# Re-timing of the TensorE and VectorE per-pair schedules: placement of the projection, back-half and token stages among the eight scan groups

A Trainium2 kernel in raw Bass, reviewed for correctness before it was run.

## The reference

~~~python
import numpy as np
import jax
import jax.numpy as jnp
def _softmax(x, axis=-1):
    return jax.nn.softmax(x, axis=axis)
def _gelu(x):
    return jax.nn.gelu(x, approximate=True)
def _silu(x):
    return jax.nn.silu(x)
def _sigmoid(x):
    return jax.nn.sigmoid(x)
def _layernorm(x, axis=-1, eps=1e-05):
    m = jnp.mean(x, axis=axis, keepdims=True)
    v = jnp.var(x, axis=axis, keepdims=True)
    return (x - m) / jnp.sqrt(v + eps)
def _scatter_add(tgt, idx, src, axis=0):
    return tgt.at[idx].add(src)
def _segment_sum(src, seg, n):
    return jax.ops.segment_sum(src, seg, n)
kernel_name = 'mk_vit_tower_cls_d1_tok_img768_r4_c4f0d3'
def setup_inputs(seed: int=0):
    np.random.seed(seed)
    _w = jnp.asarray
    def _rec_inputs():
        import jax
        import jax.numpy as jnp
        _rk = jax.random.key(seed)
        x = -0.000147625 + 0.999875 * jax.random.normal(jax.random.fold_in(_rk, 1), (64, 3, 224, 224), jnp.float32)
        cls_tok = 0.02 * jax.random.normal(jax.random.fold_in(_rk, 5), (1, 1, 192), jnp.float32)
        return (x, cls_tok)
    x, cls_tok = _rec_inputs()
    def _L0_tok_setup():
        import jax, jax.numpy as jnp
        import numpy as np
        B, NM, EMB, P, HP = (64, 3, 192, 16, 14)
        T = HP * HP
        SEQ = T + 1
        RANK = 64
        NEW_EMB = EMB
        LN_EPS = 1e-05
        key = jax.random.key(seed)
        ks = jax.random.split(key, 8)
        scale = EMB ** (-0.5)
        x = jax.random.normal(ks[0], (B, 3, HP * P, HP * P), jnp.float32)
        conv_w = 0.02 * jax.random.normal(ks[1], (NM, EMB, 3 * P * P), jnp.float32)
        class_emb = 0.02 * jax.random.normal(ks[2], (NM, EMB), jnp.float32)
        pos_emb = 0.02 * jax.random.normal(ks[3], (NM, SEQ, EMB), jnp.float32)
        M_diag = jnp.ones((NM * EMB,), jnp.float32) / NM
        M_a = 0.1 * scale * jax.random.normal(ks[4], (NM * EMB, RANK), jnp.float32) / RANK
        M_b = 0.1 * scale * jax.random.normal(ks[5], (RANK, NEW_EMB), jnp.float32) / RANK
        ln_w = jnp.ones((NEW_EMB,), jnp.float32)
        ln_b = jnp.zeros((NEW_EMB,), jnp.float32)
        return dict(x=x, conv_w=conv_w, class_emb=class_emb, pos_emb=pos_emb, M_diag=M_diag, M_a=M_a, M_b=M_b, ln_w=ln_w, ln_b=ln_b)
    _L0_tok_all = _L0_tok_setup()
    _L0_tok_in = {k: v for k, v in _L0_tok_all.items() if k in ('conv_w', 'class_emb', 'pos_emb', 'M_diag', 'M_a', 'M_b', 'ln_w', 'ln_b')}
    del _L0_tok_all
    def _L0_attn_setup():
        import jax, jax.numpy as jnp
        import numpy as np
        from jax import lax
        B_SZ, L, D, N, R = (1, 1024, 192, 16, 48)
        def _soft_clamp(x, lo=0.0001, hi=10.0):
            center = (hi + lo) / 2.0
            half_range = (hi - lo) / 2.0
            return center + half_range * jnp.tanh((x - center) / half_range)
        key = jax.random.key(seed)
        ks = jax.random.split(key, 6)
        x = jax.random.normal(ks[0], (B_SZ, L, D), jnp.float32)
        A_log = jnp.log(jnp.broadcast_to(jnp.arange(1, N + 1, dtype=jnp.float32), (D, N)))
        D_param = jnp.ones((D,), jnp.float32)
        W_bc = jax.random.normal(ks[1], (D, 2 * N), jnp.float32) / np.sqrt(D).astype(np.float32)
        W_dt = jax.random.normal(ks[2], (D, R), jnp.float32) / np.sqrt(D).astype(np.float32)
        W_dtp = jax.random.normal(ks[3], (R, D), jnp.float32) / np.sqrt(R).astype(np.float32)
        dt = jax.random.uniform(ks[4], (D,), jnp.float32, 0.001, 0.1)
        dt = jnp.clip(dt, 0.0001)
        b_dt = dt + jnp.log(-jnp.expm1(-dt))
        rms_scale = jnp.ones((D,), jnp.float32)
        return {'x': x, 'A_log': A_log, 'D_param': D_param, 'W_bc': W_bc, 'W_dt': W_dt, 'W_dtp': W_dtp, 'b_dt': b_dt, 'rms_scale': rms_scale}
    _L0_attn_all = _L0_attn_setup()
    _L0_attn_in = {k: v for k, v in _L0_attn_all.items() if k in ('A_log', 'D_param', 'W_bc', 'W_dt', 'W_dtp', 'b_dt', 'rms_scale')}
    del _L0_attn_all
    def _L0_ffn_setup():
        import jax, jax.numpy as jnp
        import numpy as np
        H = 192
        R = 64
        E = 8
        B, S = (8, 512)
        key = jax.random.key(seed)
        ks = jax.random.split(key, 10)
        s_in = 1.0 / np.sqrt(H)
        s_r = 1.0 / np.sqrt(R)
        return {'x': jax.random.normal(ks[0], (B, S, H), dtype=jnp.float32), 'enc_w': jax.random.uniform(ks[1], (H, R), jnp.float32, -s_in, s_in), 'enc_b': jax.random.uniform(ks[2], (R,), jnp.float32, -s_in, s_in), 'sw_w': jax.random.uniform(ks[3], (R, E), jnp.float32, -s_r, s_r), 'sw_b': jax.random.uniform(ks[4], (E,), jnp.float32, -s_r, s_r), 'w1': jax.random.uniform(ks[5], (E, H, R), jnp.float32, -s_in, s_in), 'b1': jax.random.uniform(ks[6], (E, R), jnp.float32, -s_in, s_in), 'w2': jax.random.uniform(ks[7], (E, R, H), jnp.float32, -s_r, s_r), 'b2': jax.random.uniform(ks[8], (E, H), jnp.float32, -s_r, s_r)}
    _L0_ffn_all = _L0_ffn_setup()
    _L0_ffn_in = {k: v for k, v in _L0_ffn_all.items() if k in ('enc_w', 'enc_b', 'sw_w', 'sw_b', 'w1', 'b1', 'w2', 'b2')}
    del _L0_ffn_all
    return {'x': x, 'cls_tok': cls_tok, 'L0_tok_conv_w': _L0_tok_in['conv_w'], 'L0_tok_class_emb': _L0_tok_in['class_emb'], 'L0_tok_pos_emb': _L0_tok_in['pos_emb'], 'L0_tok_M_diag': _L0_tok_in['M_diag'], 'L0_tok_M_a': _L0_tok_in['M_a'], 'L0_tok_M_b': _L0_tok_in['M_b'], 'L0_tok_ln_w': _L0_tok_in['ln_w'], 'L0_tok_ln_b': _L0_tok_in['ln_b'], 'L0_attn_A_log': _L0_attn_in['A_log'], 'L0_attn_D_param': _L0_attn_in['D_param'], 'L0_attn_W_bc': _L0_attn_in['W_bc'], 'L0_attn_W_dt': _L0_attn_in['W_dt'], 'L0_attn_W_dtp': _L0_attn_in['W_dtp'], 'L0_attn_b_dt': _L0_attn_in['b_dt'], 'L0_attn_rms_scale': _L0_attn_in['rms_scale'], 'L0_ffn_enc_w': _L0_ffn_in['enc_w'], 'L0_ffn_enc_b': _L0_ffn_in['enc_b'], 'L0_ffn_sw_w': _L0_ffn_in['sw_w'], 'L0_ffn_sw_b': _L0_ffn_in['sw_b'], 'L0_ffn_w1': _L0_ffn_in['w1'], 'L0_ffn_b1': _L0_ffn_in['b1'], 'L0_ffn_w2': _L0_ffn_in['w2'], 'L0_ffn_b2': _L0_ffn_in['b2']}
def reference(x, cls_tok, L0_tok_conv_w, L0_tok_class_emb, L0_tok_pos_emb, L0_tok_M_diag, L0_tok_M_a, L0_tok_M_b, L0_tok_ln_w, L0_tok_ln_b, L0_attn_A_log, L0_attn_D_param, L0_attn_W_bc, L0_attn_W_dt, L0_attn_W_dtp, L0_attn_b_dt, L0_attn_rms_scale, L0_ffn_enc_w, L0_ffn_enc_b, L0_ffn_sw_w, L0_ffn_sw_b, L0_ffn_w1, L0_ffn_b1, L0_ffn_w2, L0_ffn_b2):
    import jax
    import jax.numpy as jnp
    def _L0_tok_ref(x, conv_w, class_emb, pos_emb, M_diag, M_a, M_b, ln_w, ln_b):
        import jax, jax.numpy as jnp
        import numpy as np
        B, NM, EMB, P, HP = (64, 3, 192, 16, 14)
        T = HP * HP
        SEQ = T + 1
        RANK = 64
        NEW_EMB = EMB
        LN_EPS = 1e-05
        b = x.shape[0]
        patches = x.reshape(b, 3, HP, P, HP, P).transpose(0, 2, 4, 1, 3, 5).reshape(b, T, 3 * P * P)
        feats = jnp.einsum('btp,mep->btme', patches, conv_w)
        cls = jnp.broadcast_to(class_emb[None, None], (b, 1, NM, EMB))
        feats = jnp.concatenate([cls, feats], axis=1)
        feats = feats + pos_emb.transpose(1, 0, 2)[None]
        diag_part = jnp.einsum('bsme,me->bse', feats, M_diag.reshape(NM, EMB))
        flat = feats.reshape(b, SEQ, NM * EMB)
        low_rank = flat @ M_a @ M_b
        y = diag_part + low_rank
        mu = y.mean(-1, keepdims=True)
        var = y.var(-1, keepdims=True)
        y = (y - mu) * jax.lax.rsqrt(var + LN_EPS) * ln_w + ln_b
        return y
    def _L0_attn_ref(x, A_log, D_param, W_bc, W_dt, W_dtp, b_dt, rms_scale):
        import jax, jax.numpy as jnp
        import numpy as np
        from jax import lax
        B_SZ, L, D, N, R = (1, 1024, 192, 16, 48)
        def _soft_clamp(x, lo=0.0001, hi=10.0):
            center = (hi + lo) / 2.0
            half_range = (hi - lo) / 2.0
            return center + half_range * jnp.tanh((x - center) / half_range)
        n = A_log.shape[1]
        A = -jnp.exp(A_log)
        bc = x @ W_bc
        B_sel, C_sel = (bc[..., :n], bc[..., n:])
        delta = jax.nn.softplus(x @ W_dt @ W_dtp + b_dt)
        delta = delta * lax.rsqrt(jnp.mean(delta * delta, axis=-1, keepdims=True) + 1e-06) * rms_scale
        delta = _soft_clamp(delta, 0.0001, 10.0)
        dE = delta[..., None]
        half = 0.5 * dE * A
        denom = 1.0 - half
        A_bar = (1.0 + half) / denom
        B_bar = jnp.sqrt(dE) * B_sel[:, :, None, :] / denom
        x_prev = jnp.concatenate([jnp.zeros_like(x[:, :1]), x[:, :-1]], axis=1)
        x_in = 0.5 * (x + x_prev)
        Bx = B_bar * x_in[..., None]
        def op(left, right):
            a_l, b_l = left
            a_r, b_r = right
            return (a_r * a_l, a_r * b_l + b_r)
        _, all_h = lax.associative_scan(op, (A_bar, Bx), axis=1)
        y = jnp.sum(C_sel[:, :, None, :] * all_h, axis=-1)
        return y + D_param * x
    def _L0_ffn_ref(x, enc_w, enc_b, sw_w, sw_b, w1, b1, w2, b2):
        import jax, jax.numpy as jnp
        import numpy as np
        H = 192
        R = 64
        E = 8
        B, S = (8, 512)
        b, s, d = x.shape
        xt = x.reshape(-1, d)
        x_enc = xt @ enc_w + enc_b
        route_prob = jax.nn.softmax(x_enc @ sw_w + sw_b, axis=-1)
        route_prob_max = jnp.max(route_prob, axis=-1)
        routes = jnp.argmax(route_prob, axis=-1)
        onehot = jax.nn.one_hot(routes, E, dtype=xt.dtype)
        h = jnp.einsum('td,edr->ter', xt, w1) + b1[None]
        h = jax.nn.gelu(h, approximate=False)
        h = h * onehot[..., None]
        out = jnp.einsum('ter,erd->td', h, w2) + onehot @ b2
        out = out * route_prob_max[:, None]
        return out.reshape(b, s, d)
    h = _L0_tok_ref(x, L0_tok_conv_w, L0_tok_class_emb, L0_tok_pos_emb, L0_tok_M_diag, L0_tok_M_a, L0_tok_M_b, L0_tok_ln_w, L0_tok_ln_b)
    h = jnp.concatenate([jnp.broadcast_to(cls_tok, (h.shape[0], 1, h.shape[2])), h], axis=1)
    h = h + _L0_attn_ref(_layernorm(h, axis=-1), L0_attn_A_log, L0_attn_D_param, L0_attn_W_bc, L0_attn_W_dt, L0_attn_W_dtp, L0_attn_b_dt, L0_attn_rms_scale)
    h = h + _L0_ffn_ref(_layernorm(h, axis=-1), L0_ffn_enc_w, L0_ffn_enc_b, L0_ffn_sw_w, L0_ffn_sw_b, L0_ffn_w1, L0_ffn_b1, L0_ffn_w2, L0_ffn_b2)
    return h
_drawn_inputs = setup_inputs
def setup_inputs(seed=0):
    import zlib
    import numpy as np
    out = dict(_drawn_inputs(seed))
    spreads = {'L0_tok_M_diag': (0.3333333432674408, 0.2),
     'L0_tok_ln_w': (1.0, 0.2),
     'L0_tok_ln_b': (0.0, 0.1),
     'L0_attn_D_param': (1.0, 0.2),
     'L0_attn_rms_scale': (1.0, 0.6)}
    factors = {'L0_tok_M_a': 64.0,
     'L0_tok_M_b': 64.0,
     'L0_ffn_enc_w': 3.352,
     'L0_ffn_enc_b': 8.0,
     'L0_ffn_sw_w': 3.322,
     'L0_ffn_sw_b': 5.948,
     'L0_ffn_w1': 3.504,
     'L0_ffn_b1': 8.0,
     'L0_ffn_w2': 3.295,
     'L0_ffn_b2': 8.0}
    for name, (base, spread) in spreads.items():
        noise = np.random.default_rng([zlib.crc32(name.encode()), seed]).standard_normal(out[name].shape)
        drawn = base * np.exp(spread * noise) if base else spread * noise
        out[name] = jnp.asarray(drawn.astype(out[name].dtype))
    for name, factor in factors.items():
        out[name] = (out[name] * factor).astype(out[name].dtype)
    return out
~~~

## The kernel before

This version passed the check below.

Parts that the change does not touch are left out, as marked.

~~~python
import math
import concourse.bass as bass
from concourse import mybir
from contextlib import ExitStack
FP32 = mybir.dt.float32
BF16 = mybir.dt.bfloat16
ALU = mybir.AluOpType
ACT = mybir.ActivationFunctionType
AXIS = mybir.AxisListType
B, CH, IMG = 64, 3, 224
P, HP = 16, 14
D, N, R, NM = 192, 16, 48, 3
RANK, E, ER = 64, 8, 64
SEQ = HP * HP + 2
HT = SEQ // 2
PAIRS = B // 2
T = 2
DB = 64
K3 = D // DB
W = D + 2 * N
SEG = SEQ + 1
G = N // 2
BW = K3 * SEG
GW = 2 * BW
PH = P // 2
KR = CH * P
KP = 64 + KR
HC = E * ER // 128
MC = 2 * NM
LN_EPS = 1e-5
RMS_EPS = 1e-6
CLAMP_MID = (10.0 + 0.0001) / 2.0
CLAMP_HALF = (10.0 - 0.0001) / 2.0
MASK = float(2.0 ** 60)
ZEROS_LOADS = 5
ZEROS_FIRST = 12
ZEROS_ALL = ZEROS_FIRST + 2
FOLD_MIXED = 3 + MC
FOLD_SPREAD = FOLD_MIXED + 14
FOLD_ALL = FOLD_SPREAD + 6
# ... lines 41 to 49 left out
def build_program(nc, x, cls_tok, conv_w, class_emb, pos_emb, M_diag, M_a, M_b, ln_w, ln_b, A_log, D_param,
# ... lines 51 to 53 left out
    with ctx:
        def sb(name, shape, dt=FP32):
            return ctx.enter_context(nc.sbuf_tensor(name, shape, dt))
        def pb(name, shape, dt=FP32):
            return ctx.enter_context(nc.psum_tensor(name, shape, dt))
        def signal(name, steps):
            return Signal(ctx.enter_context(nc.semaphore(name)), steps)
# ... lines 61 to 226 left out
        SETUP_LOADS = []
# ... lines 228 to 355 left out
        def _(act):
# ... lines 357 to 417 left out
            def route_exp(p):
                act.wait_ge(*route_dve.at(p))
                nc.scalar.activation(er[:, :, :], lg[:, :, :], ACT.Exp).then_inc(route_act.sem, 1)
            def hidden(p, c, t):
                act.wait_ge(*hid_pe.at(p, T * c + t + 1))
                nc.scalar.activation(hid[:, c, t * SEQ:(t + 1) * SEQ], back_ps[:, t, 0:SEQ], ACT.Gelu,
                                     bias=b1_s[:, c:c + 1]).then_inc(hid_act.sem, 1)
            def iteration(q):
                scan, front, tok, back = (alive(q + o) for o in (0, 1, 2, -1))
                nc.scalar.preload_act_table_set("natural_log_exp_and_others")
                if front:
                    softplus(q + 1)
                if back:
                    rstd(q - 1, h2_dve, mv3, rs3, h2_rstd)
                if front:
                    rms(q + 1)
                nc.scalar.preload_act_table_set("gelu_and_others")
                if front:
                    clamp(q + 1)
                if back:
                    x2T_copy(q - 1)
                if tok:
                    rstd(q + 2, tok_stats, mv1, rs1, tok_rstd)
                if front:
                    lnd_copy(q + 1)
                if back:
                    route_exp(q - 1)
                if tok:
                    rstd(q + 2, h_ready, mv2, rs2, h_rstd)
                nc.scalar.preload_act_table_set("gelu_and_others")
                for g in range(G):
                    if front:
                        decays(q + 1, g)
                    if back:
                        hidden(q - 1, g // T, g % T)
                    if tok and g == 5:
                        xnT_copy(q + 2)
            for q in (-2, -1, 0, 1):
# ... lines 456 to 462 left out
        def _(pe):
# ... lines 464 to 466 left out
            for k in range(MC):
                last = nc.tensor.transpose(front_ps[0:RANK, k // 4, (k % 4) * 96:(k % 4 + 1) * 96], ma_s[:, k, :],
                                           idn[0:96, 0:96])
            last.then_inc(fold_pe.sem, 1)
            pe.wait_ge(fold_dve.sem, 3)
            for k in range(MC):
                bank = back_ps[:, k // 2, :] if k < 4 else b_ps[:, 0, :]
                last = nc.tensor.matmul(bank[0:96, (k % 2) * D:(k % 2 + 1) * D], maT[:, k, :], mb_s,
                                        start=True, stop=True)
            last.then_inc(fold_pe.sem, 1)
            pe.wait_ge(fold_dve.sem, FOLD_MIXED)
            pixels = conv_s.rearrange("p k (r x) -> p k x r", x=P)
            for px in range(P):
                half, col = px // PH, px % PH
                for k in range(MC):
                    last = nc.tensor.matmul(fold_banks[col // 2][64 * half:64 * half + KR, (col % 2) * D:(col % 2 + 1) * D],
                                            pixels[:, k, px, :], m_full[:, k, :], start=k == 0, stop=k == MC - 1)
            for jk in range(2 * MC):
                bank = (back_ps[:, 0, :], back_ps[:, 1, :], b_ps[:, 0, :])[jk // 4]
                last = nc.tensor.transpose(bank[0:96, (jk % 4) * HT:(jk % 4 + 1) * HT],
                                           pos_s[:, jk // MC, (jk % MC) * 96:(jk % MC + 1) * 96], idn[0:HT, 0:HT])
            for c, (w, cols) in enumerate(((wdt_s, R), (enc_s, ER))):
                nc.tensor.transpose(b_ps[0:cols, 1, c * D:c * D + 128], w[:, 0, :], idn[:, :])
                last = nc.tensor.transpose(b_ps[0:cols, 1, c * D + 128:(c + 1) * D], w[0:DB, 1, :], idn[0:DB, 0:DB])
            last.then_inc(fold_pe.sem, 1)
            pe.wait_ge(fold_dve.sem, FOLD_SPREAD)
            for j in range(2):
# ... lines 494 to 504 left out
            def tokens(p, m):
# ... lines 506 to 510 left out
                for px in range(PH):
                    pixels = x_img[:, t, j * HT * P:(j + 1) * HT * P].rearrange("p (s x) -> p x s", x=P)
                    last = nc.tensor.matmul(front_ps[0:HT, t, j * D:(j + 1) * D], pixels[:, px, :], w_eff[:, px, :],
                                            start=px == 0, stop=px == PH - 1)
                last.then_inc(tokens_pe.sem, 1)
            def to_channels(src, dst, done):
                for k in range(K3):
                    for j in range(2):
                        col = j * T * D + k * 128
                        last = nc.tensor.transpose(dst[:, k // 2, (k % 2) * SEQ + j * HT:(k % 2) * SEQ + (j + 1) * HT],
                                                   src[:, col:col + 128], idn[0:HT, 0:HT])
                    if k:
                        last.then_inc(done.sem, 1)
            def xn_transpose(p):
                pe.wait_ge(*xn_ready.at(p))
                if not first(p):
                    pe.wait_ge(*lnd_act.at(p - 1))
                to_channels(xn, front_ps, xnT_pe)
            def project(p, m):
                if m == 0:
                    pe.wait_ge(*xnT_act.at(p))
                t, j = m // 2, m % 2
                rows, cols = slice(t * DB, (t + 1) * DB), slice(1 + j * HT, 1 + (j + 1) * HT)
                for k in range(K3):
                    last = nc.tensor.matmul(front_ps[0:HT, t, j * W:(j + 1) * W], xnT[rows, k, cols], wp[rows, k, :],
                                            start=k == 0, stop=k == K3 - 1)
                last.then_inc(proj_pe.sem, 1)
            def bc_transpose(p):
                pe.wait_ge(*proj_dve.at(p))
                if alive(p + 1):
                    pe.wait_ge(*tok_stats.at(p + 1, 1))
                for j in range(2):
                    for k in range(3):
                        last = nc.tensor.transpose(front_bf[0:96, k * 256 + j * 100:k * 256 + j * 100 + HT],
                                                   split[:, j, k, :, :].rearrange("p s n -> p (s n)"), idb[0:HT, 0:HT])
                last.then_inc(bc_pe.sem, 1)
            def lnd_transpose(p):
                pe.wait_ge(*clamp_act.at(p))
                pe.wait_ge(*bc_dve.at(p))
                to_channels(lnd, front_ps, lnd_pe)
            def dot_fill(q, par):
                pe.wait_ge(*bc_dve.at(q))
                nc.tensor.matmul(b_ps[:, 0, 0:SEG], dpick[:, :], qT[:, par, 0:SEG], start=True, stop=True) \
                    .then_inc(dot_pe.sem, 1)
            def group_fill(bank, rows, g, par):
                for u in range(2):
                    last = nc.tensor.matmul(bank[:, u * SEG:(u + 1) * SEG], pick[:, 2 * g + u, :], rows[:, par, 0:SEG],
                                            start=True, stop=True)
                return last
            def b_fill(q, g, par):
                if g == 0:
                    pe.wait_ge(*acc_dve.at(q))
                elif g >= 2:
                    pe.wait_ge(*v_dve.at(q, g - 1))
                group_fill(b_ps[:, g % 2, :], bT, g, par).then_inc(b_pe.sem, 1)
            def c_fill(q, g, par):
                if not (first(q) and g < 2):
                    pe.wait_ge(*p_dve.at(q, g - 1))
                group_fill(c_ps[:, g % 2, :], cT, g, par).then_inc(c_pe.sem, 1)
            def y_transpose(p, par):
                pe.wait_ge(*y_pool.at(p))
                if not first(p):
                    pe.wait_ge(*out_dve.at(p - 1))
                for j in range(2):
                    for k in range(K3):
                        last = nc.tensor.transpose(back_ps[0:HT, j, k * 128:(k + 1) * 128],
                                                   acc[:, par, k * SEG + 1 + j * HT:k * SEG + 1 + (j + 1) * HT], idn[:, :])
                    last.then_inc(yT_pe.sem, 1)
            def x2_transpose(p):
                pe.wait_ge(*x2_dve.at(p))
                to_channels(x2, back_ps, x2T_pe)
            def logits(p):
                pe.wait_ge(*x2T_act.at(p))
                for m in range(4):
                    rows, cols = slice((m // 2) * DB, (m // 2 + 1) * DB), slice((m % 2) * HT, (m % 2 + 1) * HT)
                    for k in range(K3):
                        last = nc.tensor.matmul(back_ps[0:HT, m // 2, (m % 2) * E:(m % 2 + 1) * E], x2T[rows, k, cols], wr[rows, k, :],
                                                start=k == 0, stop=k == K3 - 1)
                last.then_inc(logit_pe.sem, 1)
            def onehot_transpose(p):
                pe.wait_ge(*route_dve.at(p))
                for m in range(4):
                    last = nc.tensor.transpose(back_ps[0:E, 1, m * HT:(m + 1) * HT], oh[:, m, :], idn[0:HT, 0:HT])
                last.then_inc(onehot_pe.sem, 1)
            def hidden(p, c):
                cols = slice(c * 128, (c + 1) * 128)
                for t in range(T):
                    if c == 0:
                        pe.wait_ge(*onehot_dve.at(p))
                    else:
                        pe.wait_ge(*hid_act.at(p, T * (c - 1) + t + 1))
                    o, rows = back_ps[:, t, 0:SEQ], slice(t * DB, (t + 1) * DB)
                    for k in range(K3):
                        nc.tensor.matmul(o, w1_s[rows, k, cols], x2T[rows, k, :], start=k == 0, stop=False)
                    rows = slice(t * DB, t * DB + E)
                    nc.tensor.matmul(o, emask[rows, cols], miss[rows, :], start=False, stop=True) \
                        .then_inc(hid_pe.sem, 1)
            def experts(p, m):
                if m == 0:
                    pe.wait_ge(*hid_act.at(p))
                o = back_ps[0:HT, m // 2, (m % 2) * D:(m % 2 + 1) * D]
                cols = slice(m * HT, (m + 1) * HT)
                for c in range(HC):
                    nc.tensor.matmul(o, hid[:, c, cols], w2_s[:, c, :], start=c == 0, stop=False)
                last = nc.tensor.matmul(o, ohT[:, cols], b2_s[:, :], start=False, stop=True)
                if m % 2:
                    last.then_inc(ffn_pe.sem, 1)
            def iteration(q, par):
                scan, front, tok, back, last = (alive(q + o) for o in (0, 1, 2, -1, -2))
                def fills(g):
                    if scan and g + 2 < G:
                        b_fill(q, g + 2, par)
                    if scan and g + 1 < G:
                        c_fill(q, g + 1, par)
                fills(0)
                if front:
                    project(q + 1, 0)
                    project(q + 1, 1)
                    project(q + 1, 2)
                    project(q + 1, 3)
                fills(1)
                if last:
                    for m in range(4):
                        experts(q - 2, m)
                fills(2)
                if back:
                    y_transpose(q - 1, 1 - par)
                if tok:
                    tokens(q + 2, 0)
                    tokens(q + 2, 1)
                fills(3)
                if tok:
                    tokens(q + 2, 2)
                    tokens(q + 2, 3)
                if back:
                    x2_transpose(q - 1)
                fills(4)
                if back:
                    logits(q - 1)
                if front:
                    bc_transpose(q + 1)
                    lnd_transpose(q + 1)
                fills(5)
                if back:
                    onehot_transpose(q - 1)
                    hidden(q - 1, 0)
                fills(6)
                if front:
                    dot_fill(q + 1, 1 - par)
                if back:
                    hidden(q - 1, 1)
                if tok:
                    xn_transpose(q + 2)
                if front:
                    b_fill(q + 1, 0, 1 - par)
                    b_fill(q + 1, 1, 1 - par)
                    c_fill(q + 1, 0, 1 - par)
                if back:
                    hidden(q - 1, 2)
                    hidden(q - 1, 3)
            for q in (-2, -1, 0, 1):
                iteration(q, q % 2)
            with pe.Fori(0, (PAIRS - 4) // 2) as i:
                iteration(i * 2 + 2, 0)
                iteration(i * 2 + 3, 1)
            for q in range(PAIRS - 2, PAIRS + 2):
                iteration(q, q % 2)
        @block.vector
        def _(dve):
            v = nc.vector
            dve.wait_ge(weights_in.sem, SETUP_LOADS[0])
            dve.wait_ge(zeros_set.sem, ZEROS_FIRST)
            v.memset(eps[:, 0:1], LN_EPS).then_inc(consts_set.sem, 1)
            v.memset(eps[:, 1:2], RMS_EPS).then_inc(consts_set.sem, 1)
            v.memset(eps[:, 2:3], -CLAMP_MID / CLAMP_HALF).then_inc(consts_set.sem, 1)
            v.memset(eps[:, 3:4], CLAMP_MID).then_inc(consts_set.sem, 1)
            v.tensor_copy(idb[:, :], idn[:, :]).then_inc(consts_set.sem, 1)
            v.tensor_tensor(pos_s[:, 0, :], pos_s[:, 0, :], cls_s, ALU.add).then_inc(fold_dve.sem, 1)
            dve.wait_ge(fold_pe.sem, 1)
            v.tensor_copy(maT[:, 0:4, :], front_ps[0:RANK, 0, 0:4 * 96].rearrange("p (k n) -> p k n", k=4)) \
                .then_inc(fold_dve.sem, 1)
            v.tensor_copy(maT[:, 4:6, :], front_ps[0:RANK, 1, 0:2 * 96].rearrange("p (k n) -> p k n", k=2)) \
                .then_inc(fold_dve.sem, 1)
            dve.wait_ge(fold_pe.sem, 2)
            for k in range(MC):
                bank = back_ps[:, k // 2, :] if k < 4 else b_ps[:, 0, :]
                v.scalar_tensor_tensor(m_full[:, k, :], eyes[:, k % 2, :], md_s[:, k:k + 1],
                                       bank[0:96, (k % 2) * D:(k % 2 + 1) * D], ALU.mult, ALU.add) \
                    .then_inc(fold_dve.sem, 1)
            dve.wait_ge(fold_pe.sem, 3)
            for b, bank in enumerate(fold_banks):
                for rows in (slice(0, KR), slice(64, KP)):
                    v.tensor_copy(w_eff[rows, 2 * b:2 * b + 2, :],
                                  bank[rows, 0:2 * D].rearrange("p (k n) -> p k n", k=2)).then_inc(fold_dve.sem, 1)
            flat = posT.rearrange("p j k t -> p (j k t)")
            for b, bank in enumerate((back_ps[:, 0, :], back_ps[:, 1, :], b_ps[:, 0, :])):
                v.tensor_copy(flat[:, b * 4 * HT:(b + 1) * 4 * HT], bank[0:96, 0:4 * HT]).then_inc(fold_dve.sem, 1)
            v.tensor_copy(wdtT, b_ps[0:R, 1, 0:D]).then_inc(fold_dve.sem, 1)
            v.tensor_copy(encT, b_ps[0:ER, 1, D:2 * D]).then_inc(fold_dve.sem, 1)
            v.tensor_copy(encb_r, encb_s.broadcast_to([ER, HT])).then_inc(fold_dve.sem, 1)
            dve.wait_ge(fold_pe.sem, 4)
            v.tensor_copy(wp[:, 0:2, 0:D], front_ps[:, 0, 0:2 * D].rearrange("p (k n) -> p k n", k=2)) \
                .then_inc(fold_dve.sem, 1)
            v.tensor_copy(wp[:, 2, 0:D], front_ps[:, 1, 0:D]).then_inc(fold_dve.sem, 1)
            v.tensor_copy(wr[:, :, :], back_ps[:, 1, 0:K3 * E].rearrange("p (k e) -> p k e", k=K3)) \
                .then_inc(fold_dve.sem, 1)
            v.tensor_tensor(br_t[:, :], swb_s, b_ps[0:HT, 0, 0:E], ALU.add).then_inc(fold_dve.sem, 1)
            v.tensor_copy(tok_bias[:, :, :], back_ps[0:HT, 0, 0:2 * D].rearrange("p (j d) -> p j d", j=2)) \
                .then_inc(fold_dve.sem, 1)
            v.tensor_scalar(a_bias[:, :, :], alog_s, -0.5, 0.5 * math.log(2.0), ALU.mult, ALU.add) \
                .then_inc(fold_dve.sem, 1)
            dve.wait_ge(fold_dve.sem, FOLD_ALL)
            dve.wait_ge(zeros_set.sem, ZEROS_ALL)
            def over_tiles(t, width):
                return t.unsqueeze(1).broadcast_to([HT, 4, width])
            def statistics(p, src, six, mv, done, base):
                for m in range(4):
                    v.bn_stats(six[:, m, :], tile(src[:, :], m)).then_inc(done.sem, 1)
                dve.wait_ge(*done.at(p, base + 4))
                v.tensor_copy(six_count[:, :], six[:, :, 0]).then_inc(done.sem, 1)
                for m in range(4):
                    v.bn_aggr(mv[:, m, :], six[:, m, :]).then_inc(done.sem, 1)
            def normalise(dst, src, mv, rs, done):
                for m in range(4):
                    v.tensor_scalar(tile(dst[:, :], m), tile(src[:, :], m), mv[:, m, 0:1], rs[:, 1, m:m + 1],
                                    ALU.subtract, ALU.mult).then_inc(done.sem, 1)
            def tok_1(p):
                dve.wait_ge(*tokens_pe.at(p))
                v.tensor_tensor(by_image(y_tok[:, :]),
                                front_ps[0:HT, :, 0:2 * D].rearrange("p t (a d) -> p t a d", a=2 * K3),
                                over_images(tok_bias[:, :, :]), ALU.add).then_inc(tok_stats.sem, 1)
                dve.wait_ge(*tok_stats.at(p, 1))
                statistics(p, y_tok, bn6, mv1, tok_stats, 1)
            def tok_2(p):
                dve.wait_ge(*tok_rstd.at(p))
                if not first(p):
                    dve.wait_ge(*hres_ready.at(p - 1))
                normalise(h_tok, y_tok, mv1, rs1, h_ready)
                dve.wait_ge(*h_ready.at(p, 4))
                v.tensor_tensor(by_image(h_tok[:, :]), by_image(h_tok[:, :]), over_images(lnw[:, :, :]), ALU.mult).then_inc(h_ready.sem, 1)
                dve.wait_ge(*h_ready.at(p, 5))
                v.tensor_tensor(by_image(h_tok[:, :]), by_image(h_tok[:, :]), over_images(lnb[:, :, :]), ALU.add).then_inc(h_ready.sem, 1)
                dve.wait_ge(*h_ready.at(p, 6))
                statistics(p, h_tok, bn6b, mv2, h_ready, 6)
            def tok_3(p):
                dve.wait_ge(*h_rstd.at(p))
                if not first(p):
                    dve.wait_ge(*xnT_pe.at(p - 1))
                    dve.wait_ge(*hres_ready.at(p - 1))
                normalise(xn, h_tok, mv2, rs2, xn_ready)
            def proj_1(p):
                dve.wait_ge(*proj_pe.at(p))
                wide = front_ps[0:HT, :, 0:2 * W].rearrange("p t (j w) -> p t j w", j=2)
                for t in range(T):
                    v.tensor_tensor(xd[:, :].rearrange("p (j k t d) -> p t j k d", j=2, k=K3, t=T)[:, t],
                                    wide[:, t, :, 0:D].rearrange("p j (k d) -> p j k d", k=K3),
                                    bdt_t[:, :, :].rearrange("p j (k d) -> p j k d", k=K3), ALU.add) \
                        .then_inc(proj_dve.sem, 1)
                for k in range(2):
                    v.tensor_copy(bcq[:, :, k, :].rearrange("p j (t n) -> p t j n", t=T),
                                  wide[:, :, :, D + N * k:D + N * (k + 1)]).then_inc(proj_dve.sem, 1)
                dve.wait_ge(*proj_dve.at(p, 2))
                v.scalar_tensor_tensor(nx[:, :], xd[:, :], -1.0, xd[:, :], ALU.mult, ALU.min).then_inc(proj_dve.sem, 1)
                dve.wait_ge(*proj_dve.at(p, 4))
# ... lines 775 to 779 left out
                for s, rest in enumerate((res1, res2, None)):
                    dve.wait_ge(*proj_dve.at(p, 7 + 2 * s))
                    v.tensor_copy(split[:, :, :, s, :], src[:, :, :, :]).then_inc(proj_dve.sem, 1)
                    if rest is not None:
# ... lines 784 to 786 left out
                        src = rest
            def proj_2(p):
                dve.wait_ge(*softplus_act.at(p))
                v.tensor_scalar(rem[:, :], ex[:, :], 1.0, 1.0, ALU.add, ALU.subtract).then_inc(softplus_dve.sem, 1)
# ... lines 791 to 802 left out
            def bc_copy(p, par):
                dve.wait_ge(*bc_pe.at(p))
                for k, dst in enumerate((bT, cT, qT)):
                    v.tensor_copy(dst[:, par, 1:SEG].rearrange("p (j w) -> p j w", j=2),
                                  front_bf[0:96, k * 256:k * 256 + 200].rearrange("p (j w) -> p j w", j=2)[:, :, 0:HT]) \
                        .then_inc(bc_dve.sem, 1)
            def g_make(p):
                dve.wait_ge(*lnd_act.at(p, 2))
                v.tensor_tensor(gT[:, :, 1:], xnT[:, :, 1:], xnT[:, :, 0:SEQ], ALU.add).then_inc(g_dve.sem, 1)
                dve.wait_ge(*g_dve.at(p, 1))
                v.scalar_tensor_tensor(gT[:, :, 1:], sqT[:, :, :], 0.25, gT[:, :, 1:], ALU.mult, ALU.mult) \
                    .then_inc(g_dve.sem, 1)
            def dot_term(q, par):
                dve.wait_ge(*dot_pe.at(q))
                dve.wait_ge(*g_dve.at(q))
                v.tensor_tensor(acc[:, par, :].rearrange("p (k w) -> p k w", k=K3), gT[:, :, :],
                                b_ps[:, 0, 0:SEG].unsqueeze(1).broadcast_to([128, K3, SEG]), ALU.mult) \
                    .then_inc(acc_dve.sem, 1)
            def v_make(q, g):
                dve.wait_ge(*b_pe.at(q, g + 1))
                if not (first(q) and g < 2):
                    dve.wait_ge(*z_pool.at(q, g - 1))
                for_states = gT[:, :, :].unsqueeze(1).broadcast_to([128, 2, K3, SEG])
                for_blocks = b_ps[:, g % 2, 0:2 * SEG].rearrange("p (u w) -> p u w", u=2).unsqueeze(2) \
                    .broadcast_to([128, 2, K3, SEG])
                v.tensor_tensor(v_buf[:, g % 2, 1:].rearrange("p (u k w) -> p u k w", u=2, k=K3),
                                for_states, for_blocks, ALU.mult).then_inc(v_dve.sem, 1)
            def scan_group(q, g):
                dve.wait_ge(*z_pool.at(q, g + 1))
                dve.wait_ge(*a_act.at(q, 6 * g + 6))
                if not (first(q) and g < 2):
                    dve.wait_ge(*y_pool.at(q, 2 * (g - 1)))
                v.tensor_tensor_scan(p_buf[:, g % 2, :], z_buf[:, g % 2, :], a_ring[:, g, :], 0.0, ALU.add, ALU.mult) \
                    .then_inc(scan_dve.sem, 1)
                dve.wait_ge(*c_pe.at(q, g + 1))
                dve.wait_ge(*scan_dve.at(q, g + 1))
                s = p_buf[:, g % 2, :].rearrange("p (u k w) -> p u k w", u=2, k=K3)
                for_blocks = c_ps[:, g % 2, 0:2 * SEG].rearrange("p (u w) -> p u w", u=2).unsqueeze(2) \
                    .broadcast_to([128, 2, K3, SEG])
                v.tensor_tensor(s, s, for_blocks, ALU.mult) \
                    .then_inc(p_dve.sem, 1)
            def back_1(p, par):
                dve.wait_ge(*hres_ready.at(p))
                for j in range(2):
                    dve.wait_ge(*yT_pe.at(p, j + 1))
                    cols = slice(j * T * D, (j + 1) * T * D)
                    v.tensor_tensor(h2[:, cols], hres[:, par, cols], back_ps[0:HT, j, 0:T * D], ALU.add) \
                        .then_inc(h2_dve.sem, 1)
                dve.wait_ge(*h2_dve.at(p, 2))
                statistics(p, h2, bn6c, mv3, h2_dve, 2)
            def back_2(p):
                dve.wait_ge(*h2_rstd.at(p))
                if not first(p):
                    dve.wait_ge(*out_stored.at(p - 1))
                normalise(x2, h2, mv3, rs3, x2_dve)
            def back_3(p):
                s = route_dve
                dve.wait_ge(*logit_pe.at(p))
                v.tensor_tensor(lg[:, :, :].rearrange("p (t j) e -> p t j e", t=T),
                                back_ps[0:HT, :, 0:2 * E].rearrange("p t (j e) -> p t j e", j=2),
                                br_t[:, :].unsqueeze(1).unsqueeze(1).broadcast_to([HT, T, 2, E]), ALU.add).then_inc(s.sem, 1)
                dve.wait_ge(*s.at(p, 1))
                v.tensor_reduce(lmax[:, 0, :], lg[:, :, :], AXIS.X, ALU.max).then_inc(s.sem, 1)
                dve.wait_ge(*s.at(p, 2))
                v.tensor_tensor(lg[:, :, :], lg[:, :, :], lmax[:, 0, :].unsqueeze(2).broadcast_to([HT, 4, E]),
                                ALU.subtract).then_inc(s.sem, 1)
                dve.wait_ge(*s.at(p, 3))
                v.tensor_scalar(rank[:, :, :], lg[:, :, :], 0.0, None, ALU.is_equal).then_inc(s.sem, 1)
                dve.wait_ge(*s.at(p, 4))
                v.tensor_tensor(rank[:, :, :], rank[:, :, :], over_tiles(desc[:, :], E), ALU.mult).then_inc(s.sem, 1)
                dve.wait_ge(*s.at(p, 5))
                v.tensor_reduce(lmax[:, 1, :], rank[:, :, :], AXIS.X, ALU.max).then_inc(s.sem, 1)
                dve.wait_ge(*s.at(p, 6))
                v.tensor_tensor(oh[:, :, :], rank[:, :, :], lmax[:, 1, :].unsqueeze(2).broadcast_to([HT, 4, E]),
                                ALU.is_equal).then_inc(s.sem, 1)
            def back_4(p):
                dve.wait_ge(*onehot_pe.at(p))
                v.tensor_copy(ohT[:, :], back_ps[0:E, 1, 0:T * SEQ]).then_inc(onehot_dve.sem, 1)
                for t in range(T):
                    v.tensor_scalar(miss[t * DB:t * DB + E, :], back_ps[0:E, 1, t * SEQ:(t + 1) * SEQ], -1.0, None,
                                    ALU.add).then_inc(onehot_dve.sem, 1)
            def back_5(p):
                s = out_dve
                dve.wait_ge(*route_act.at(p))
                v.tensor_reduce(pm[:, 0, :], er[:, :, :], AXIS.X, ALU.add).then_inc(s.sem, 1)
                dve.wait_ge(*s.at(p, 1))
                v.reciprocal(pm[:, 1, :], pm[:, 0, :]).then_inc(s.sem, 1)
                dve.wait_ge(*s.at(p, 2))
                for m in range(4):
                    if m % 2 == 0:
                        dve.wait_ge(*ffn_pe.at(p, m // 2 + 1))
                    made = back_ps[0:HT, m // 2, (m % 2) * D:(m % 2 + 1) * D].rearrange("p (k d) -> p k d", k=K3)
                    v.scalar_tensor_tensor(tile(o_t[:, :], m), made, pm[:, 1, m:m + 1], tile(h2[:, :], m),
                                           ALU.mult, ALU.add).then_inc(s.sem, 1)
            def iteration(q, par):
                scan, front, tok, back, last = (alive(q + o) for o in (0, 1, 2, -1, -2))
                def step(g):
                    if scan and g + 1 < G:
                        v_make(q, g + 1)
                    if front and g + 1 == G:
                        v_make(q + 1, 0)
                    if scan:
                        scan_group(q, g)
                step(0)
                step(1)
                if front:
                    proj_1(q + 1)
                step(2)
                if last:
                    back_5(q - 2)
                if front:
                    proj_2(q + 1)
                if back:
                    back_1(q - 1, 1 - par)
                step(3)
                if front:
                    proj_3(q + 1)
                if back:
                    back_2(q - 1)
                if tok:
                    tok_1(q + 2)
                step(4)
                if front:
                    bc_copy(q + 1, 1 - par)
                if back:
                    back_3(q - 1)
                if tok:
                    tok_2(q + 2)
                if back:
                    back_4(q - 1)
                step(5)
                if tok:
                    tok_3(q + 2)
                step(6)
                if front:
                    g_make(q + 1)
                    dot_term(q + 1, 1 - par)
                step(7)
            for q in (-2, -1, 0, 1):
                iteration(q, q % 2)
            with dve.Fori(0, (PAIRS - 4) // 2) as i:
                iteration(i * 2 + 2, 0)
                iteration(i * 2 + 3, 1)
            for q in range(PAIRS - 2, PAIRS + 2):
                iteration(q, q % 2)
_INS = ["x", "cls_tok", "L0_tok_conv_w", "L0_tok_class_emb", "L0_tok_pos_emb", "L0_tok_M_diag", "L0_tok_M_a",
        "L0_tok_M_b", "L0_tok_ln_w", "L0_tok_ln_b", "L0_attn_A_log", "L0_attn_D_param", "L0_attn_W_bc",
        "L0_attn_W_dt", "L0_attn_W_dtp", "L0_attn_b_dt", "L0_attn_rms_scale", "L0_ffn_enc_w", "L0_ffn_enc_b",
        "L0_ffn_sw_w", "L0_ffn_sw_b", "L0_ffn_w1", "L0_ffn_b1", "L0_ffn_w2", "L0_ffn_b2"]
def shape_constants():
    import numpy as np
    ident = np.eye(128, dtype=np.float32)
    eye_split = np.ascontiguousarray(np.eye(D, dtype=np.float32).reshape(2, 96, D).transpose(1, 0, 2))
    one, mask_bits = (np.array([f], np.float32).view(np.uint16)[1] for f in (1.0, MASK))
    pick = np.zeros((3, T, N, N, 128), np.uint16)
    dot = np.zeros((3, T * N, 128), np.uint16)
    for t in range(T):
        for n in range(N):
            pick[:, t, n, n, t * DB:(t + 1) * DB] = one
        dot[:, t, t * DB:(t + 1) * DB] = one
    mask = np.repeat(np.eye(E, dtype=np.uint16) * mask_bits, ER, axis=1)
    desc = np.tile(np.arange(E, 0, -1, dtype=np.float32), (HT, 1))
    return {"ident": ident, "eye_split": eye_split, "state_pick": pick.reshape(3 * T * N, N, 128),
            "dot_pick": dot.reshape(3 * T * N, 128), "expert_mask": mask, "rank_desc": desc}
def kernel(**inputs):
    import numpy as _np
    import concourse.bacc as _bacc
    from concourse import mybir as _mybir
    from concourse.bass_utils import run_bass_kernel_spmd as _run
    nc = _bacc.Bacc("TRN2", target_bir_lowering=False, num_devices=1)
    arrays, args = {}, []
    for name, value in [(n, inputs[n]) for n in _INS] + list(shape_constants().items()):
        a = _np.ascontiguousarray(value)
        arrays[f"in_{name}_dram"] = a
        args.append(nc.dram_tensor(f"in_{name}_dram", a.shape, _mybir.dt.from_np(a.dtype), kind="ExternalInput").ap())
    args.append(nc.dram_tensor("out_0_dram", (B, SEQ, D), FP32, kind="ExternalOutput").ap())
    build_program(nc, *args)
    r = _run(nc, [arrays], core_ids=[0])
    return r.results[0]["out_0_dram"]
~~~

## The change

The change redistributes the stages of the software pipeline over the eight scan groups of an iteration on TensorE and VectorE. The back half of the previous pair (residual, LayerNorm, routing, experts) starts and ends earlier, and the front half of the next pair moves about one group later. On TensorE, long runs of tokens and projections are broken up by the transposes and logits, so that the scan's fills and the serial back-half chain wait less. No stage's arithmetic, buffers or semaphore counts are altered.

~~~diff
--- before.py
+++ after.py
@@ -622,52 +622,57 @@
                         b_fill(q, g + 2, par)
                     if scan and g + 1 < G:
                         c_fill(q, g + 1, par)
                 fills(0)
-                if front:
-                    project(q + 1, 0)
-                    project(q + 1, 1)
-                    project(q + 1, 2)
-                    project(q + 1, 3)
-                fills(1)
                 if last:
                     for m in range(4):
                         experts(q - 2, m)
+                fills(1)
+                if front:
+                    project(q + 1, 0)
+                    project(q + 1, 1)
+                if back:
+                    y_transpose(q - 1, 1 - par)
+                if front:
+                    project(q + 1, 2)
+                    project(q + 1, 3)
                 fills(2)
-                if back:
-                    y_transpose(q - 1, 1 - par)
                 if tok:
                     tokens(q + 2, 0)
+                if back:
+                    x2_transpose(q - 1)
+                if tok:
                     tokens(q + 2, 1)
                 fills(3)
                 if tok:
                     tokens(q + 2, 2)
+                if back:
+                    logits(q - 1)
+                if tok:
                     tokens(q + 2, 3)
-                if back:
-                    x2_transpose(q - 1)
                 fills(4)
                 if back:
-                    logits(q - 1)
+                    onehot_transpose(q - 1)
                 if front:
                     bc_transpose(q + 1)
                     lnd_transpose(q + 1)
+                if back:
+                    hidden(q - 1, 0)
                 fills(5)
                 if back:
-                    onehot_transpose(q - 1)
-                    hidden(q - 1, 0)
+                    hidden(q - 1, 1)
                 fills(6)
                 if front:
                     dot_fill(q + 1, 1 - par)
                 if back:
-                    hidden(q - 1, 1)
+                    hidden(q - 1, 2)
                 if tok:
                     xn_transpose(q + 2)
                 if front:
                     b_fill(q + 1, 0, 1 - par)
                     b_fill(q + 1, 1, 1 - par)
                     c_fill(q + 1, 0, 1 - par)
                 if back:
-                    hidden(q - 1, 2)
                     hidden(q - 1, 3)
             for q in (-2, -1, 0, 1):
                 iteration(q, q % 2)
             with pe.Fori(0, (PAIRS - 4) // 2) as i:
@@ -904,37 +909,37 @@
                     if scan:
                         scan_group(q, g)
                 step(0)
                 step(1)
-                if front:
-                    proj_1(q + 1)
-                step(2)
                 if last:
                     back_5(q - 2)
-                if front:
-                    proj_2(q + 1)
+                step(2)
+                if front:
+                    proj_1(q + 1)
                 if back:
                     back_1(q - 1, 1 - par)
                 step(3)
+                if back:
+                    back_2(q - 1)
+                if front:
+                    proj_2(q + 1)
+                step(4)
+                if back:
+                    back_3(q - 1)
                 if front:
                     proj_3(q + 1)
-                if back:
-                    back_2(q - 1)
                 if tok:
                     tok_1(q + 2)
-                step(4)
+                step(5)
                 if front:
                     bc_copy(q + 1, 1 - par)
                 if back:
-                    back_3(q - 1)
+                    back_4(q - 1)
                 if tok:
                     tok_2(q + 2)
-                if back:
-                    back_4(q - 1)
-                step(5)
+                step(6)
                 if tok:
                     tok_3(q + 2)
-                step(6)
                 if front:
                     g_make(q + 1)
                     dot_term(q + 1, 1 - par)
                 step(7)
~~~

## The check

The check is the build for the chip, then a run in the instruction-level simulator with its race detector on. The run must end, and the outputs must be finite and agree with the reference within bounds. The ways it can end:

A. it passes
B. a data race: two accesses to the same memory (SBUF, PSUM or DRAM) that nothing orders, a PSUM bank conflict among them
C. a semaphore race: a wait that different increments can meet, or an increment or clear that is not ordered with a wait and can change what the wait sees
D. deadlock or hang: instructions wait on each other for ever, whether the build finds the cycle, the simulator stops, or the run times out
E. NaN or inf turns up in an output or on the way
F. wrong values: finite, but they differ from the reference by more than the check allows
G. a read of memory that was never written or still holds another tile's data, or an access out of bounds
H. the build refuses the kernel: no space, an operand or instruction that the hardware rules do not allow, or a check of the builder such as low-precision accumulation
I. the chip stops the program with an error

## The review, before the run

The diff moves calls only inside the `iteration` functions of TensorE and VectorE. ScalarE's `iteration` is untouched. Every stage is still called once per live pair, so increments per pair match the waits: 7 on `route_dve`, 2 on `yT_pe`, 8 on `hid_pe`. The risk is therefore a cycle between three in-order queues, or a buffer whose reuse was ordered only by program order.

**New orders at q = 1, the first trip with both back (pair 0) and front (pair 2)**
- VectorE: step(2), `proj_1(2)`, `back_1(0)`, step(3), `back_2(0)`, `proj_2(2)`, step(4), `back_3(0)`, `proj_3(2)`, `tok_1(3)`.
- TensorE: fills(2), `tokens(3,0)`, `x2_transpose(0)`, `tokens(3,1)`, fills(3), `tokens(3,2)`, `logits(0)`, `tokens(3,3)`, fills(4).
- ScalarE: `softplus(2)`, `rstd(0)`, `rms(2)`, `clamp(2)`, `x2T_copy(0)`, `rstd(3)`, `lnd_copy(2)`, `route_exp(0)`.

**Least trusted place: `back_3` now stands before `proj_3`**
- `back_3(0)` begins with `dve.wait_ge(*logit_pe.at(p))`.
- `logits(0)` on TensorE begins with `pe.wait_ge(*x2T_act.at(p))`.
- `x2T_copy(0)` on ScalarE is queued behind `if front: clamp(q + 1)`, which is `clamp(2)`.
- `clamp(2)` needs delta after RMS normalisation and `rms_scale`.

The bodies of `proj_3` and `clamp` are not shown, but the visible code leaves little choice. `rms_scale` varies along the free dimension in the token-major layout, so ScalarE's per-partition scale cannot apply it. The product is therefore likely made on VectorE, after `rms` and before the tanh. `lnd_transpose` waits on `clamp_act`, so what `proj_3` makes for this path likely passes through ScalarE's clamp (or `rms`, which also precedes `x2T_copy`).

The cycle is: `back_3(0)` → `logits(0)` → `x2T_copy(0)` → `clamp(2)` → `proj_3(2)`, which sits behind `back_3(0)` in VectorE's queue. In the old order `proj_3` followed step(3) and `back_3` followed step(4), so VectorE released the clamp first. ScalarE's order still assumes that.

Iterations −2, −1 and 0 have no back stage, so they run. At q = 1 VectorE stops at `logit_pe`, TensorE at `x2T_act` and ScalarE at the clamp's input. The scan cannot go past group 4.

**Checked and found safe**
- `experts(q-2)` before fills(1): it needs `hid_act` from the previous iteration. `back_5(q-2)` before step(2) then releases `out_dve` for `y_transpose(q-1)`, so back_ps is read before it is overwritten.
- `y_transpose` earlier: `y_pool.at(p)` is complete before `scan_group(q,1)`, which waits on the same total.
- `x2_transpose` before fills(3): `back_2` precedes step(4), the first step to need fills(3). `h2_rstd` needs only `proj_1` and `back_1`, both earlier.
- `tokens(q+2)` after the projections: `proj_1` follows step(2), and fills(2) waits only on step(1).
- `onehot_transpose` ahead of `bc_transpose`: `route_dve` comes from `back_3`, which precedes `tok_1` and `bc_copy`. No second cycle here.
- `hidden(q-1,0)` before fills(5): `back_4` precedes step(6), the first to need `b_fill(q,7)`.
- `hidden(q-1,2)` before `xn_transpose`: it needs the gelus of chunk 1, which come before `xnT_copy` at g = 5.
- front_ps users keep their relative order: project, tokens, bc, lnd, xn.
- gT: `g_make(q+1)` still follows `v_make(q,7)` in step(6).
- Shapes, dtypes, slices, PSUM start/stop flags and numerics are unchanged. No new reads appear, so no uninitialised data or build rule is involved.

The build does not order raw queues, so the stall would appear when the simulator can no longer advance.

Chances: A 4%, B 2%, C 1%, D 91%, E 0.5%, F 0.5%, G 0.5%, H 0.3%, I 0.2%.

Forecast: D.

## The result

The version deadlocked.

~~~text
DeadlockException: Deadlock detected!
simulate(): machine quiescent with 59 timeline(s) still parked — deadlock:
  core 0 I-1095: parked on SemWait { wait: SyncWait { sync_type: semaphore, id: 122, ant_name: Some("delta_dve"), wait_mode: sem_ge_imm, wait_value: Some(12), wait_reg: None }, receive_overhead_ns: 8 }
  core 0 I-1097: parked on DeviceAcquire { device: Engine { engine: Activation, component: WAIT_STAGE }, role: OTHER, parts: DeviceParts { mask: 65535, mode: 0 } }
  core 0 I-1098: parked on DeviceAcquire { device: Engine { engine: Activation, component: WAIT_STAGE }, role: OTHER, parts: DeviceParts { mask: 65535, mode: 0 } }
  core 0 I-1100: parked on DeviceAcquire { device: Engine { engine: Activation, component: WAIT_STAGE }, role: OTHER, parts: DeviceParts { mask: 65535, mode: 0 } }
  core 0 I-1101: parked on DeviceAcquire { device: Engine { engine: Activation, component: WAIT_STAGE }, role: OTHER, parts: DeviceParts { mask: 65535, mode: 0 } }
  core 0 I-1103: parked on DeviceAcquire { device: Engine { engine: Activation, component: WAIT_STAGE }, role: OTHER, parts: DeviceParts { mask: 65535, mode: 0 } }
  core 0 I-1105: parked on DeviceAcquire { device: Engine { engine: Activation, component: WAIT_STAGE }, role: OTHER, parts: DeviceParts { mask: 65535, mode: 0 } }
  core 0 I-1107: parked on DeviceAcquire { device: Engine { engine: Activation, component: WAIT_STAGE }, role: OTHER, parts: DeviceParts { mask: 65535, mode: 0 } }
  core 0 I-160: parked on SemWait { wait: SyncWait { sync_type: semaphore, id: 108, ant_name: Some("tokens_pe"), wait_mode: sem_ge_imm, wait_value: Some(16), wait_reg: None }, receive_overhead_ns: 0 }
  core 0 I-2253: parked on DeviceAcquire { device: Engine { engine: PE, component: WAIT_STAGE }, role: OTHER, parts: DeviceParts { mask: 65535, mode: 0 } }
  core 0 I-2253: parked on SemWait { wait: SyncWait { sync_type: semaphore, id: 144, ant_name: Some("x2T_act"), wait_mode: sem_ge_imm, wait_value: Some(2), wait_reg: None }, receive_overhead_ns: 29 }
  core 0 I-2254: parked on DeviceAcquire { device: Engine { engine: PE, component: WAIT_STAGE }, role: OTHER, parts: DeviceParts { mask: 65535, mode: 0 } }
  core 0 I-2255: parked on DeviceAcquire { device: Engine { engine: PE, component: WAIT_STAGE }, role: OTHER, parts: DeviceParts { mask: 65535, mode: 0 } }
  core 0 I-2256: parked on DeviceAcquire { device: Engine { engine: PE, component: WAIT_STAGE }, role: OTHER, parts: DeviceParts { mask: 65535, mode: 0 } }
[cut]
~~~

## The repair

A later version passed the same check. Against the failing version:

~~~diff
--- before.py
+++ after.py
@@ -423,25 +423,25 @@
                 nc.scalar.activation(hid[:, c, t * SEQ:(t + 1) * SEQ], back_ps[:, t, 0:SEQ], ACT.Gelu,
                                      bias=b1_s[:, c:c + 1]).then_inc(hid_act.sem, 1)
             def iteration(q):
                 scan, front, tok, back = (alive(q + o) for o in (0, 1, 2, -1))
                 nc.scalar.preload_act_table_set("natural_log_exp_and_others")
                 if front:
                     softplus(q + 1)
                 if back:
                     rstd(q - 1, h2_dve, mv3, rs3, h2_rstd)
+                if back:
+                    x2T_copy(q - 1)
                 if front:
                     rms(q + 1)
                 nc.scalar.preload_act_table_set("gelu_and_others")
                 if front:
                     clamp(q + 1)
-                if back:
-                    x2T_copy(q - 1)
                 if tok:
                     rstd(q + 2, tok_stats, mv1, rs1, tok_rstd)
                 if front:
                     lnd_copy(q + 1)
                 if back:
                     route_exp(q - 1)
                 if tok:
                     rstd(q + 2, h_ready, mv2, rs2, h_rstd)
                 nc.scalar.preload_act_table_set("gelu_and_others")
@@ -917,22 +917,22 @@
                     proj_1(q + 1)
                 if back:
                     back_1(q - 1, 1 - par)
                 step(3)
                 if back:
                     back_2(q - 1)
                 if front:
                     proj_2(q + 1)
                 step(4)
+                if front:
+                    proj_3(q + 1)
                 if back:
                     back_3(q - 1)
-                if front:
-                    proj_3(q + 1)
                 if tok:
                     tok_1(q + 2)
                 step(5)
                 if front:
                     bc_copy(q + 1, 1 - par)
                 if back:
                     back_4(q - 1)
                 if tok:
                     tok_2(q + 2)
~~~

## Which parts matter

Each of these was run through the same check:

- only the part of the repair at lines 432 to 432 (from `if front:`) of the failing version: failed with a data race ("PsumBankConflict: PSUM bank conflict (core 0): Activation READ(back_ps) and the earlier PE WRITE(back_ps) both use PSUM bank 7, partitions 0-31, and nothing orders them: the earlier instruction is PE instruction #443 and engine Activation is only synchronized with PE instructions through #427. Two engines may not access one 2048-byte PSUM bank within the same 32-partition quadrant at the same time, reads included and whether or not their bytes overlap (here partitions 0-7 on PE and 0-127 on Activation): the bank is one single-ported RAM per partition and")
- only the part of the repair at lines 437 to 438 (from `if back:`) of the failing version: deadlocked, as before
- only the part of the repair at lines 926 to 929 (from `if back:`) of the failing version: passed the check

## Why

The fault is the new order on VectorE after `step(4)`: `back_3(q - 1)` now stands before `proj_3(q + 1)`, while ScalarE's order is unchanged. The first trip with both a back pair and a front pair is q = 1, with back pair 0 and front pair 2.

Positions in code order on that trip:
- VectorE: `back_3(0)`, then `proj_3(2)`. `back_3` opens with `dve.wait_ge(*logit_pe.at(p))`.
- TensorE: `tokens(3,2)`, `logits(0)`, `tokens(3,3)`. `logits` opens with `pe.wait_ge(*x2T_act.at(p))`.
- ScalarE: `rms(2)`, `clamp(2)`, then `x2T_copy(0)`.

Who waits for whom:
1. ScalarE is parked on `delta_dve` at 12, ahead of `x2T_copy(0)`. The missing increment is in `proj_3(2)`.
2. `proj_3(2)` stands behind `back_3(0)`, which needs `logit_pe`.
3. `logit_pe` comes from `logits(0)`, which needs `x2T_act`.
4. `x2T_act` comes from `x2T_copy(0)`, which stands behind ScalarE's wait.

The message agrees. I-2253 is parked on PE for `x2T_act` at 2, and `logits` is the only shown TensorE call that waits on it. I-160 waits for `tokens_pe` at 16. Each `tokens` call adds one. Pairs 0 to 2 give 12, and the three calls of pair 3 ahead of `logits(0)` give 15. The sixteenth is `tokens(3,3)`, behind `logits(0)`. That wait is a victim and fixes the trip as q = 1. The Activation entries at `WAIT_STAGE` are queued instructions.

The old order had `proj_3` after `step(3)` and `back_3` after `step(4)`. VectorE then released ScalarE before it asked for the logits.

The part at lines 926 to 929, which puts `proj_3(q + 1)` ahead of `back_3(q - 1)`, passed the check alone. It is a cure: link 2 disappears, so ScalarE's wait can be met before VectorE waits for the logits. This run also places the missing `delta_dve` increment in `proj_3`, since `proj_2` already stood ahead of `back_3`.

The ScalarE move is not needed to pass. Its two halves, run separately, are not fair trials:
- Line 432 alone adds a second `x2T_copy` per pair and keeps the first. It failed with a PSUM bank conflict on `back_ps`: PE wrote partitions 0-7, and Activation read 0-127. Of the PE writes shown, only `onehot_transpose` covers just those eight partitions (`back_ps[0:E, 1, ...]`). That call follows `logits` and needs `route_dve`, so the run got past the point of the deadlock. The kept `x2T_copy`, behind `clamp`, is the likely reader that nothing orders.
- Lines 437 to 438 alone remove the only `x2T_copy`, so nothing can raise `x2T_act`. That deadlock would arise with either VectorE order.

The first of these suggests that moving `x2T_copy` ahead of `rms` would also break the cycle at link 4. The whole move on ScalarE, with VectorE left as it was, is not run.

Not settled: whether the `delta_dve` wait is in `rms` or in `clamp`, because both bodies are left out; which engine issued I-160; and VectorE's own parked line, which is cut from the message. Its place in `back_3` follows from queue order and from the part that passed.

## On a chip

Yes, the kernel would hang on a chip: three in-order engine queues wait on semaphores whose increments stand behind those same waits, and timing cannot undo that. This rests on the code order and on the Trainium skill page "Debugging Trainium Hangs", which lists an unsatisfiable set of semaphore waits among the causes of kernel hangs. No run on a chip is shown.

## The review in hindsight

The review was right in letter, cause and trip. The deciding step was to write out the three queues for q = 1 side by side and follow "`back_3(0)` → `logits(0)` → `x2T_copy(0)` → `clamp(2)` → `proj_3(2)`". The observation that "ScalarE's order still assumes that" named why moving calls on VectorE broke an order that ScalarE, left untouched, relied on.

The bodies of `proj_3`, `rms` and `clamp` are left out. The review bridged the gap by asking which engine must apply `rms_scale`, and by noting that `lnd_transpose` waits only on `clamp_act` and `bc_dve`. The part at lines 926 to 929, which passed alone, confirms that `proj_3` holds the missing increment.

It placed ScalarE's stop at "the clamp's input". The tool names only `delta_dve`, so the wait may be in `rms` instead. The review had allowed for that, since `rms` also precedes `x2T_copy`, and the cycle is the same either way.

## What to carry to other kernels

When calls are moved within some in-order engine queues, write out every engine's order for each trip with a different set of live stages, including the engines the change leaves alone. For each pair of calls that changed places, follow each wait of the call that now comes earlier through the other queues, and see whether any comes back to the call that was put behind it. Matching increment counts do not rule out such a cycle. When a move is tested in halves, one half may duplicate or drop a call, and its failure then says little about the move itself.
